# A change to a kernel

A Trainium2 kernel in Tile. Each change is traced through the code before it is run; then its result is given, and at the end why.

## The reference

~~~python
import numpy as np
import jax
import jax.numpy as jnp
def _softmax(x, axis=-1):
    return jax.nn.softmax(x, axis=axis)
def _gelu(x):
    return jax.nn.gelu(x, approximate=True)
def _silu(x):
    return jax.nn.silu(x)
def _sigmoid(x):
    return jax.nn.sigmoid(x)
def _layernorm(x, axis=-1, eps=1e-5):
    m = jnp.mean(x, axis=axis, keepdims=True)
    v = jnp.var(x, axis=axis, keepdims=True)
    return (x - m) / jnp.sqrt(v + eps)
def _scatter_add(tgt, idx, src, axis=0):
    return tgt.at[idx].add(src)
def _segment_sum(src, seg, n):
    return jax.ops.segment_sum(src, seg, n)
kernel_name = 'mk_rec_standalone_d1_rec_18f4fe'
def setup_inputs(seed: int = 0):
    np.random.seed(seed)
    _w = jnp.asarray
    def _rec_inputs():
        import jax
        import jax.numpy as jnp
        _rk = jax.random.key(seed)
        r_inputs = 7.22013e-05 + 1.00017 * jax.random.normal(jax.random.fold_in(_rk, 1), (4096, 32, 64), jnp.float32)
        return r_inputs
    r_inputs = _rec_inputs()
    def _L0_rec_setup():
        import jax, jax.numpy as jnp
        import numpy as np
        key = jax.random.key(seed)
        k1, k2 = jax.random.split(key)
        B, F, D = (4096, 32, 64)
        P = F * (F - 1) // 2
        inputs = jax.random.normal(k1, (B, F, D), dtype=jnp.float32)
        W = jax.random.normal(k2, (P, D, D), dtype=jnp.float32) * 0.05
        return {'inputs': inputs, 'W': W}
    _L0_rec_all = _L0_rec_setup()
    _L0_rec_in = {k: v for k, v in _L0_rec_all.items() if k in ('W', )}
    del _L0_rec_all
    return {
        "r_inputs": r_inputs,
        "L0_rec_W": _L0_rec_in["W"],
    }
def reference(r_inputs, L0_rec_W):
    import jax
    import jax.numpy as jnp
    def _L0_rec_ref(inputs, W):
        import jax, jax.numpy as jnp
        import numpy as np
        F = inputs.shape[1]
        idx_i, idx_j = np.triu_indices(F, k=1)
        vi = inputs[:, idx_i, :]
        vj = inputs[:, idx_j, :]
        vidots = jnp.einsum('bpd,pde->bpe', vi, W)
        return vidots * vj
    y = _L0_rec_ref(r_inputs, L0_rec_W)
    return y
~~~

## The kernel

This version passes the check below.

~~~python
from contextlib import ExitStack
import concourse.bass as bass
import concourse.tile as tile
from concourse import mybir
from concourse.masks import make_identity
from concourse._compat import with_exitstack
F32 = mybir.dt.float32
@with_exitstack
def kernel_body(
    ctx: ExitStack,
    tc: tile.TileContext,
    x: bass.AP,
    w: bass.AP,
    out: bass.AP,
):
    nc = tc.nc
    B, F, D = x.shape
    P = 128
    assert 2 * D == P and B % P == 0
    NT = B // P
    NP = F * (F - 1) // 2
    E2 = D // 2
    BANK = 512
    CH = BANK // E2
    p0 = [i * (F - 1) - i * (i - 1) // 2 for i in range(F)]
    groups = [
        [(0, 3)],
        [(3, 5), (5, 7)],
        [(7, 9), (9, 11)],
        [(11, 14), (14, 17)],
        [(17, 20), (20, 23), (23, 26), (26, 29), (29, 31)],
    ]
    RUN = max(b - a for g in groups for a, b in g) + 1
    cap = max(p0[g[-1][1]] - p0[g[0][0]] for g in groups)
    cuts = [*range(0, NP, P), NP]
    wrows = list(zip(cuts[:-1], cuts[1:]))
    NX = 3
    const = ctx.enter_context(tc.tile_pool(name="const", bufs=1))
    rpool = ctx.enter_context(tc.tile_pool(name="rpool", bufs=1))
    ppool = ctx.enter_context(tc.tile_pool(name="ppool", bufs=2))
    xpool = ctx.enter_context(tc.tile_pool(name="xpool", bufs=NX))
    xtpool = ctx.enter_context(tc.tile_pool(name="xtpool", bufs=6))
    opool = ctx.enter_context(tc.tile_pool(name="opool", bufs=3))
    psum = ctx.enter_context(tc.tile_pool(name="psum", bufs=3, space=bass.MemoryType.PSUM))
    tpsum = ctx.enter_context(tc.tile_pool(name="tpsum", bufs=2, space=bass.MemoryType.PSUM))
    ident = const.tile([P, P], F32, tag="ident", name="ident")
    make_identity(nc, ident)
    xs = {}
    def load_x(t: int, eng):
        xs[t] = xpool.tile([P, F + 1, D], F32, tag="xs", name=f"xs_{t}")
        nc.gpsimd.memset(xs[t][:, 0, :], 0.0)
        eng.dma_start(out=xs[t][:, 1:, :], in_=x[t * P : (t + 1) * P])
    wflat = w.rearrange("p d e -> p (d e)")
    raw = {}
    wT = [
        const.tile([P, b - a, E2], F32, tag=f"w{c}", name=f"wT_{c}")
        for c, (a, b) in enumerate(wrows)
    ]
    EP = 8
    EU = BANK // P
    def load_w(c: int):
        a, b = wrows[c]
        raw[c] = rpool.tile([P, D * D], F32, tag="raw", name=f"raw_{c}")
        nc.sync.dma_start(out=raw[c][: b - a, :], in_=wflat[a:b])
    def turn_w(c: int, k: int, copy):
        r = wrows[c][1] - wrows[c][0]
        rp = ppool.tile([P, EP, 2, D], F32, tag="rp", name=f"rp_{c}_{k}")
        src = raw[c][:r, :].rearrange("p (d h e) -> p e h d", h=2, d=D)
        copy(rp[:r], src[:, k * EP : (k + 1) * EP])
        if k == E2 // EP - 1 and c + 1 < len(wrows):
            load_w(c + 1)
        for u in range(0, EP, EU):
            e0 = k * EP + u
            pt = tpsum.tile([P, EU, P], F32, tag="pt", name=f"ptw_{c}_{e0}")
            for n in range(EU):
                nc.tensor.transpose(
                    pt[:, n, :r],
                    rp[:r, u + n].rearrange("p h d -> p (h d)"),
                    ident[:r, :r],
                )
            nc.scalar.copy(
                wT[c][:, :, e0 : e0 + EU], pt[:, :, :r].rearrange("p e r -> p r e")
            )
    def turn_x(t: int, a: int, b: int):
        pt = tpsum.tile([P, RUN, P], F32, tag="pt", name=f"ptx_{t}_{a}")
        for n in range(b - a + 1):
            nc.tensor.transpose(
                pt[:, n, :],
                xs[t][:, a + n : a + n + 2, :].rearrange("p f d -> p (f d)"),
                ident,
            )
        xT = xtpool.tile([P, RUN, P], F32, tag="xT", name=f"xT_{t}_{a}")
        nc.scalar.copy(xT[:, : b - a + 1, :], pt[:, : b - a + 1, :])
        return xT
    load_x(0, nc.scalar)
    load_w(0)
    for t in range(1, NX):
        load_x(t, nc.sync)
    blocks = [(t, g) for g in range(len(groups)) for t in range(NX)]
    blocks += [(t, g) for t in range(NX, NT) for g in range(len(groups))]
    steps = [
        (t, g, r, i, c0, min(CH, F - 1 - i - c0))
        for t, g in blocks
        for r in groups[g]
        for i in range(*r)
        for c0 in range(0, F - 1 - i, CH)
    ]
    AHEAD = 6
    due: dict = {}
    seen = set()
    for s, (t, g, r, i, c0, m) in enumerate(steps):
        if (t, r) not in seen:
            seen.add((t, r))
            due.setdefault(max(0, s - AHEAD), []).append(("x", t, r))
        for c, (a, b) in enumerate(wrows):
            if c and a < p0[i] + c0 + m and c not in seen:
                seen.add(c)
                for k in range(E2 // EP):
                    due.setdefault(s - 18 + 4 * k, []).append(("w", c, k))
    engines = [nc.vector.tensor_copy, nc.gpsimd.tensor_copy, nc.scalar.copy, nc.vector.tensor_copy]
    for k in range(E2 // EP):
        turn_w(0, k, engines[k])
    xT = {}
    ot = None
    for s, (t, g, r, i, c0, m) in enumerate(steps):
        for what, *args in due.get(s, ()):
            if what == "x":
                tt, rr = args
                xT[tt, rr] = turn_x(tt, *rr)
            else:
                turn_w(*args, nc.gpsimd.tensor_copy)
        base, end = p0[groups[g][0][0]], p0[groups[g][-1][1]]
        pa = p0[i] + c0
        if pa == base:
            ot = opool.tile([P, cap, D], F32, tag="ot", name=f"ot_{t}_{g}")
        ps = psum.tile([P, 2, CH, E2], F32, tag="ps", name=f"ps_{s}")
        for c, (a, b) in enumerate(wrows):
            lo, hi = max(pa, a), min(pa + m, b)
            if lo < hi:
                for h in range(2):
                    rows = slice(h * D, (h + 1) * D)
                    nc.tensor.matmul(
                        ps[:, h, lo - pa : hi - pa, :],
                        xT[t, r][rows, i - r[0] + 1 - h, :],
                        wT[c][rows, lo - a : hi - a, :],
                        start=True,
                        stop=True,
                    )
        o = pa - base
        j = i + 1 + c0
        nc.vector.tensor_mul(
            ot[:, o : o + m, :].rearrange("p m (h e) -> p m h e", h=2),
            ps[:, :, :m, :].rearrange("p h m e -> p m h e"),
            xs[t][:, j + 1 : j + 1 + m, :].rearrange("p m (h e) -> p m h e", h=2),
        )
        if pa + m == end:
            nc.sync.dma_start(
                out=out[t * P : (t + 1) * P, base:end, :],
                in_=ot[:, : end - base, :],
            )
            if g == len(groups) - 1 and t + NX < NT:
                load_x(t + NX, nc.sync)
_INS = ["r_inputs", "L0_rec_W"]
_OUTS = [((4096, 496, 64), "float32")]
def kernel(**inputs):
    import numpy as _np
    import concourse.bacc as _bacc
    import concourse.tile as _tile
    from concourse import mybir as _mybir
    from concourse.bass_utils import run_bass_kernel_spmd as _run
    nc = _bacc.Bacc("TRN2", target_bir_lowering=False, num_devices=1)
    arrays, args = {}, []
    for name in _INS:
        a = _np.ascontiguousarray(inputs[name])
        arrays[f"in_{name}_dram"] = a
        args.append(nc.dram_tensor(f"in_{name}_dram", a.shape, _mybir.dt.from_np(a.dtype), kind="ExternalInput").ap())
    for i, (shape, dtype) in enumerate(_OUTS):
        dt = _mybir.dt.from_np(_np.dtype(dtype))
        args.append(nc.dram_tensor(f"out_{i}_dram", shape, dt, kind="ExternalOutput").ap())
    with _tile.TileContext(nc) as tc:
        kernel_body(tc, *args)
    r = _run(nc, [arrays], core_ids=[0])
    return r.results[0]["out_0_dram"]
~~~

## The check

Each version is built for the chip and then run in the instruction-level simulator with its race detector on. The run must end, and the outputs must be finite and agree with the reference within bounds. A version can fail by a data race, a semaphore race, a deadlock, NaN or inf, wrong values, a read of memory that it has not written, or a refusal by the build. The simulator fills memory that was never written with NaN and refuses most reads of bytes that still belong to an earlier tile. Tile gives a tile its slot at its first write; tiles of one tag take their slots in the order in which the code first writes them, while other ready work may be reordered; a deadlock over slots is found when the kernel is built.

## Change 1, to the kernel above

~~~diff
--- before.py
+++ after.py
@@ -16,150 +16,159 @@
     nc = tc.nc
     B, F, D = x.shape
     P = 128
-    assert 2 * D == P and B % P == 0
-    NT = B // P
+    NB = 2
+    assert 2 * D == P and B % (NB * P) == 0
+    NBLK = B // (NB * P)
     NP = F * (F - 1) // 2
     E2 = D // 2
     BANK = 512
     CH = BANK // E2
+    RUN = 2 * BANK // P
     p0 = [i * (F - 1) - i * (i - 1) // 2 for i in range(F)]
-    groups = [
-        [(0, 3)],
-        [(3, 5), (5, 7)],
-        [(7, 9), (9, 11)],
-        [(11, 14), (14, 17)],
-        [(17, 20), (20, 23), (23, 26), (26, 29), (29, 31)],
-    ]
-    RUN = max(b - a for g in groups for a, b in g) + 1
-    cap = max(p0[g[-1][1]] - p0[g[0][0]] for g in groups)
+    groups = [(0, 3), (3, 7), (7, 11), (11, 17), (17, F - 1)]
+    cap = max(p0[b] - p0[a] for a, b in groups)
+    aside = (1, 3, 5, 7, 9, 11, 13)
     cuts = [*range(0, NP, P), NP]
     wrows = list(zip(cuts[:-1], cuts[1:]))
-    NX = 3
     const = ctx.enter_context(tc.tile_pool(name="const", bufs=1))
-    rpool = ctx.enter_context(tc.tile_pool(name="rpool", bufs=1))
-    ppool = ctx.enter_context(tc.tile_pool(name="ppool", bufs=2))
-    xpool = ctx.enter_context(tc.tile_pool(name="xpool", bufs=NX))
-    xtpool = ctx.enter_context(tc.tile_pool(name="xtpool", bufs=6))
+    xpool = ctx.enter_context(tc.tile_pool(name="xpool", bufs=2))
+    xtpool = ctx.enter_context(tc.tile_pool(name="xtpool", bufs=4))
+    tpool = ctx.enter_context(tc.tile_pool(name="tpool", bufs=3))
     opool = ctx.enter_context(tc.tile_pool(name="opool", bufs=3))
-    psum = ctx.enter_context(tc.tile_pool(name="psum", bufs=3, space=bass.MemoryType.PSUM))
-    tpsum = ctx.enter_context(tc.tile_pool(name="tpsum", bufs=2, space=bass.MemoryType.PSUM))
+    psum = ctx.enter_context(tc.tile_pool(name="psum", bufs=4, space=bass.MemoryType.PSUM))
     ident = const.tile([P, P], F32, tag="ident", name="ident")
     make_identity(nc, ident)
     xs = {}
-    def load_x(t: int, eng):
-        xs[t] = xpool.tile([P, F + 1, D], F32, tag="xs", name=f"xs_{t}")
-        nc.gpsimd.memset(xs[t][:, 0, :], 0.0)
-        eng.dma_start(out=xs[t][:, 1:, :], in_=x[t * P : (t + 1) * P])
+    def rows_of(dram: bass.AP, blk: int) -> bass.AP:
+        return dram[blk * NB * P : (blk + 1) * NB * P]
+    def new_x(blk: int):
+        xs[blk] = xpool.tile([P, 1 + NB * F, D], F32, tag="xs", name=f"xs_{blk}")
+        nc.gpsimd.memset(xs[blk][:, 0, :], 0.0)
+    def load_x(blk: int, eng, k0: int = 0, k1: int = NB):
+        src = rows_of(x, blk).rearrange("(p k) f d -> p (k f) d", k=NB)
+        eng.dma_start(out=xs[blk][:, 1 + k0 * F : 1 + k1 * F, :], in_=src[:, k0 * F : k1 * F, :])
     wflat = w.rearrange("p d e -> p (d e)")
     raw = {}
     wT = [
         const.tile([P, b - a, E2], F32, tag=f"w{c}", name=f"wT_{c}")
         for c, (a, b) in enumerate(wrows)
     ]
-    EP = 8
-    EU = BANK // P
+    EU = 2 * BANK // P
+    NU = E2 // EU
     def load_w(c: int):
         a, b = wrows[c]
-        raw[c] = rpool.tile([P, D * D], F32, tag="raw", name=f"raw_{c}")
+        raw[c] = opool.tile([P, D * D], F32, tag="ot", name=f"raw_{c}")
         nc.sync.dma_start(out=raw[c][: b - a, :], in_=wflat[a:b])
-    def turn_w(c: int, k: int, copy):
+    def order_w(c: int, k: int, copy):
         r = wrows[c][1] - wrows[c][0]
-        rp = ppool.tile([P, EP, 2, D], F32, tag="rp", name=f"rp_{c}_{k}")
+        rp = tpool.tile([P, EU, 2, D], F32, tag="tmp", name=f"rp_{c}_{k}")
         src = raw[c][:r, :].rearrange("p (d h e) -> p e h d", h=2, d=D)
-        copy(rp[:r], src[:, k * EP : (k + 1) * EP])
-        if k == E2 // EP - 1 and c + 1 < len(wrows):
-            load_w(c + 1)
-        for u in range(0, EP, EU):
-            e0 = k * EP + u
-            pt = tpsum.tile([P, EU, P], F32, tag="pt", name=f"ptw_{c}_{e0}")
-            for n in range(EU):
-                nc.tensor.transpose(
-                    pt[:, n, :r],
-                    rp[:r, u + n].rearrange("p h d -> p (h d)"),
-                    ident[:r, :r],
-                )
-            nc.scalar.copy(
-                wT[c][:, :, e0 : e0 + EU], pt[:, :, :r].rearrange("p e r -> p r e")
+        copy(rp[:r], src[:, k * EU : (k + 1) * EU])
+        return rp
+    def turn_w(c: int, k: int, rp, copy):
+        r = wrows[c][1] - wrows[c][0]
+        pt = psum.tile([P, EU, P], F32, tag="ps", name=f"ptw_{c}_{k}")
+        for n in range(EU):
+            nc.tensor.transpose(
+                pt[:, n, :r], rp[:r, n].rearrange("p h d -> p (h d)"), ident[:r, :r]
             )
-    def turn_x(t: int, a: int, b: int):
-        pt = tpsum.tile([P, RUN, P], F32, tag="pt", name=f"ptx_{t}_{a}")
-        for n in range(b - a + 1):
+        copy(wT[c][:, :, k * EU : (k + 1) * EU], pt[:, :, :r].rearrange("p e r -> p r e"))
+    def turn_x(blk: int, k: int, q: int, copy):
+        pt = psum.tile([P, RUN, P], F32, tag="ps", name=f"ptx_{blk}_{k}_{q}")
+        for n in range(RUN):
+            s = k * F + q * RUN + n
             nc.tensor.transpose(
-                pt[:, n, :],
-                xs[t][:, a + n : a + n + 2, :].rearrange("p f d -> p (f d)"),
-                ident,
+                pt[:, n, :], xs[blk][:, s : s + 2, :].rearrange("p f d -> p (f d)"), ident
             )
-        xT = xtpool.tile([P, RUN, P], F32, tag="xT", name=f"xT_{t}_{a}")
-        nc.scalar.copy(xT[:, : b - a + 1, :], pt[:, : b - a + 1, :])
+        xT = xtpool.tile([P, RUN, P], F32, tag="xT", name=f"xT_{blk}_{k}_{q}")
+        copy(xT, pt)
         return xT
-    load_x(0, nc.scalar)
-    load_w(0)
-    for t in range(1, NX):
-        load_x(t, nc.sync)
-    blocks = [(t, g) for g in range(len(groups)) for t in range(NX)]
-    blocks += [(t, g) for t in range(NX, NT) for g in range(len(groups))]
     steps = [
-        (t, g, r, i, c0, min(CH, F - 1 - i - c0))
-        for t, g in blocks
-        for r in groups[g]
-        for i in range(*r)
+        (g, i, c0, min(CH, F - 1 - i - c0))
+        for g, (a, b) in enumerate(groups)
+        for i in range(a, b)
         for c0 in range(0, F - 1 - i, CH)
     ]
-    AHEAD = 6
+    NS = len(steps)
+    first = {}
+    for s, (_, i, _, _) in enumerate(steps):
+        first.setdefault(i, s)
+    AHEAD = 4
     due: dict = {}
-    seen = set()
-    for s, (t, g, r, i, c0, m) in enumerate(steps):
-        if (t, r) not in seen:
-            seen.add((t, r))
-            due.setdefault(max(0, s - AHEAD), []).append(("x", t, r))
-        for c, (a, b) in enumerate(wrows):
-            if c and a < p0[i] + c0 + m and c not in seen:
-                seen.add(c)
-                for k in range(E2 // EP):
-                    due.setdefault(s - 18 + 4 * k, []).append(("w", c, k))
-    engines = [nc.vector.tensor_copy, nc.gpsimd.tensor_copy, nc.scalar.copy, nc.vector.tensor_copy]
-    for k in range(E2 // EP):
-        turn_w(0, k, engines[k])
-    xT = {}
+    for t in range(NBLK * NB):
+        for q in range(F // RUN):
+            at = t * NS + (first[q * RUN - 1] if q else 0) - AHEAD
+            due.setdefault(max(0, at), []).append(("x", t // NB, t % NB, q))
+    for c, at in enumerate([None, (2, 4, 5, 7), (9, 11, 13, 15), (20, 22, 25, 28)]):
+        for k in range(NU) if c else ():
+            due.setdefault(at[k], []).append(("w", c, k))
+    LATE = 6
+    new_x(0)
+    load_x(0, nc.scalar, 0, 1)
+    load_w(0)
+    load_w(1)
+    load_x(0, nc.sync, 1, NB)
+    load_w(2)
+    new_x(1)
+    load_x(1, nc.sync)
+    v, p, a = nc.vector.tensor_copy, nc.gpsimd.tensor_copy, nc.scalar.copy
+    xT = {(0, 0, 0): turn_x(0, 0, 0, v)}
+    due[0] = [d for d in due[0] if d != ("x", 0, 0, 0)]
+    rps = [order_w(0, k, copy) for k, copy in ((0, v), (1, p))]
+    turn_w(0, 0, rps[0], a)
+    rps.append(order_w(0, 2, v))
+    turn_w(0, 1, rps[1], a)
+    rps.append(order_w(0, 3, v))
+    turn_w(0, 2, rps[2], v)
+    turn_w(0, 3, rps[3], a)
+    load_w(3)
     ot = None
-    for s, (t, g, r, i, c0, m) in enumerate(steps):
+    for s in range(NBLK * NB * NS):
+        t, st = divmod(s, NS)
+        blk, kt = divmod(t, NB)
+        g, i, c0, m = steps[st]
+        if st == LATE and kt == 0 and blk and blk + 1 < NBLK:
+            new_x(blk + 1)
+            load_x(blk + 1, nc.scalar)
         for what, *args in due.get(s, ()):
             if what == "x":
-                tt, rr = args
-                xT[tt, rr] = turn_x(tt, *rr)
+                xT[tuple(args)] = turn_x(*args, a)
             else:
-                turn_w(*args, nc.gpsimd.tensor_copy)
-        base, end = p0[groups[g][0][0]], p0[groups[g][-1][1]]
+                c, k = args
+                turn_w(c, k, order_w(c, k, (v, p)[k % 2]), a)
+        base, end = p0[groups[g][0]], p0[groups[g][1]]
         pa = p0[i] + c0
         if pa == base:
             ot = opool.tile([P, cap, D], F32, tag="ot", name=f"ot_{t}_{g}")
         ps = psum.tile([P, 2, CH, E2], F32, tag="ps", name=f"ps_{s}")
-        for c, (a, b) in enumerate(wrows):
-            lo, hi = max(pa, a), min(pa + m, b)
+        for c, (lo, hi) in enumerate(wrows):
+            lo, hi = max(pa, lo), min(pa + m, hi)
             if lo < hi:
                 for h in range(2):
-                    rows = slice(h * D, (h + 1) * D)
+                    n = i + 1 - h
                     nc.tensor.matmul(
                         ps[:, h, lo - pa : hi - pa, :],
-                        xT[t, r][rows, i - r[0] + 1 - h, :],
-                        wT[c][rows, lo - a : hi - a, :],
+                        xT[blk, kt, n // RUN][h * D : (h + 1) * D, n % RUN, :],
+                        wT[c][h * D : (h + 1) * D, lo - wrows[c][0] : hi - wrows[c][0], :],
                         start=True,
                         stop=True,
                     )
         o = pa - base
-        j = i + 1 + c0
-        nc.vector.tensor_mul(
-            ot[:, o : o + m, :].rearrange("p m (h e) -> p m h e", h=2),
-            ps[:, :, :m, :].rearrange("p h m e -> p m h e"),
-            xs[t][:, j + 1 : j + 1 + m, :].rearrange("p m (h e) -> p m h e", h=2),
-        )
+        j = 1 + kt * F + i + 1 + c0
+        dst = ot[:, o : o + m, :].rearrange("p m (h e) -> p m h e", h=2)
+        src = ps[:, :, :m, :].rearrange("p h m e -> p m h e")
+        xj = xs[blk][:, j : j + m, :].rearrange("p m (h e) -> p m h e", h=2)
+        if i in aside and c0 == 0:
+            tmp = tpool.tile([P, CH, 2, E2], F32, tag="tmp", name=f"tmp_{s}")
+            nc.scalar.copy(tmp, src)
+            nc.gpsimd.tensor_mul(dst, tmp, xj)
+        else:
+            nc.vector.tensor_mul(dst, src, xj)
         if pa + m == end:
             nc.sync.dma_start(
-                out=out[t * P : (t + 1) * P, base:end, :],
+                out=rows_of(out, blk).rearrange("(p k) n d -> p k n d", k=NB)[:, kt, base:end, :],
                 in_=ot[:, : end - base, :],
             )
-            if g == len(groups) - 1 and t + NX < NT:
-                load_x(t + NX, nc.sync)
 _INS = ["r_inputs", "L0_rec_W"]
 _OUTS = [((4096, 496, 64), "float32")]
 def kernel(**inputs):
~~~

### Trace

1. The hunks, in order.
   - Constants: `NB = 2`, `NBLK` = 16, `RUN` = 8, flat `groups`, new `aside`.
   - Pools: `rpool`, `ppool` and `tpsum` are gone; `xpool` has 2 slots, `xtpool` 4, `tpool` 3, `opool` 3, `psum` 4.
   - `load_x` and `new_x`: `xs` becomes [128, 65, 64], for block 0 filled in part loads.
   - `load_w`: `raw` moves to `opool` under tag "ot".
   - `order_w`, `turn_w`: `rp` uses tag "tmp", and `pt` uses tag "ps".
   - `turn_x`: fixed runs of 8, tag "ps".
   - Schedule: new `steps`, `due`, `LATE` and an explicit preamble.
   - Main loop: new xT indices, the aside path through `tmp`, and a new output rearrangement.

2. SBUF space per partition. The four `wT` tiles hold 3 × 16384 + 112 × 32 × 4 = 63488 B. `ident` takes 512. `xs` takes 2 × 65 × 256 = 33280. `xT` takes 4 × 4096 = 16384. "tmp" takes 3 × 4096 = 12288. With p0[3] = 90, p0[7] = 196, p0[11] = 286, p0[17] = 391 and 496 at the end, `cap` is 106, so "ot" takes 3 × 27136 = 81408. The sum is 207360 B against about 208 KiB = 212992 B, so it fits. Each "ps" tile is 4096 B, two banks; four fill exactly eight banks.

3. Do the new field indices name the right data? Slot s of xT holds `xs[s]` on partitions 0–63 and `xs[s+1]` on 64–127. For h = 0, n = i + 1 gives `xs[kF+i+1]`, field i of row k. For h = 1, n = i, whose upper half is also `xs[kF+i+1]`. The last slot is 32 + 31 = 63 and reads up to index 64 of 65. Slot 0 reads the zero row written by `new_x`. For j, `1 + kt * F + i + 1 + c0` is field i+1+c0. The DRAM views of x and out both use "(p k)" with k = 2, so rows agree.

4. Are the early reads covered by the partial load? `turn_x(0, 0, 0, v)` reads indices 0 to 8, inside the memset row and the first half load [1, 33). For k = 0, q = 3 the highest index is 32, inside the same load. This closes.

5. Matmul outputs and operands. `ps[:, h, ...]` holds 512 fp32 per h, so one bank. Two weight chunks in one bank write disjoint columns with `start=True`; the PSUM page of the Trainium skill says this clears bits, not data, and neither group accumulates afterwards. The aside path copies PSUM with ScalarE into SBUF, then GpSimd multiplies SBUF operands only, which is legal. For i up to 13, 31 − i is at least 18, so m = 16 and `tmp` is full.

6. Step numbering. Rows i = 0 to 14 have two chunks and 15 to 30 one, so NS = 46. Step 0 is (i=0, c0=0), step 1 (0, 16), step 2 (1, 0), step 3 (1, 16), step 4 (2, 0), step 5 (2, 16), step 6 (3, 0), step 7 (3, 16). xT turns fall at 10, 26, 34 and 42. With four slots, the turn at 42 replaces q = 0 of the same t, last used at i = 7, so xT rotates without a cycle. Chunk 1 of the weights is due at steps 2, 4, 5, 7, before step 8 (i = 4, p0 = 118) reaches row 128.

7. Does tag "ot" rotate? First writes in code order are raw_0, raw_1, raw_2, then raw_3 from `load_w(3)` before the loop, then ot_0_0. raw_0 is read by four `order_w(0, k)` calls in the preamble, so its slot goes to raw_3. The three slots now hold raw_1, raw_2 and raw_3. ot_0_0 is first written by the VectorE `tensor_mul` of step 0. The earliest slot to come back is that of raw_1, whose last reader is `order_w(1, 3)`, due at step 7. raw_2 is read until step 15 and raw_3 until step 28.

8. Can the four readers of raw_1 be moved ahead of step 0's multiply? Ready work may be reordered, so this is followed through the other tags. Step 0 and step 1 matmuls fill ps_0 and ps_1; both wait for multiplies into ot_0_0. `order_w(1, 0)` writes rp_1_0, and ptw_1_0 takes a PSUM slot and frees it after the ScalarE copy. ps_2 is filled, the aside copy moves it to tmp_2 and frees it; tmp_2 then waits on the GpSimd multiply into ot_0_0. ps_3 is filled and held. Live PSUM tiles: ps_0, ps_1, ps_3.

9. Continuing, rp_1_1 and ptw_1_1 (step 4) can pass through the fourth slot. ps_4 then takes it and is held. At step 5, rp_1_2 can be written, but ptw_1_2 needs a "ps" slot, and ps_0, ps_1, ps_3 and ps_4 all wait for ot_0_0. Does `order_w(1, 3)` need that PSUM tile? Its rp_1_3 is of tag "tmp", and tmp_6 of step 6 (i = 3 is in `aside`) comes before it in the tag's order. tmp_6 is written from ps_6, which stands behind ptw_1_2 and ps_5 in tag "ps". So rp_1_3 can never be written.

10. The cycle is then: ot_0_0 waits for raw_1's release; that waits for `order_w(1, 3)`; that waits for tmp_6, ps_6 and ptw_1_2; those wait for a PSUM slot held by ps_0; ps_0 waits for the multiply into ot_0_0. Keeping plain code order on VectorE only closes it sooner.

11. Remaining places. `new_x(2)` at t = 2, step 6 takes the slot of block 0, whose last reads are at t = 1, earlier in code. The preamble's rps rotate through three "tmp" slots, with rps[0] used by `turn_w(0, 0)` before rps[3] is written. Neither adds a fault.

12. Weighing: indices, space and operand legality hold. The slot cycle on tag "ot" with three slots, three outstanding raw tiles and an output tile first written before any is released does not depend on timing and survives the permitted reordering. It should be found while the kernel is built, before any value is computed. The forecast is a deadlock.

Verdict before the run: it deadlocks (chance of passing: 4 in 100).

### Result

The version deadlocked.

~~~text
DeadlockException: Deadlock detected!
Tile xs_2_844 (needed by I-846, InstDMACopy from kernel.py::49) is waiting for a slot of tag 'xs' of pool 'xpool' (bufs=2); all of that tag's slots are held by xs_0_82, xs_1_92.
Tile ptw_1_2_205 (needed by I-206, InstMatmult from kernel.py::72) is waiting for a slot of tag 'ps' of pool 'psum' (bufs=4); all of that tag's slots are held by ps_0_157, ps_1_161, ps_3_183, ps_4_199.
Tile ot_0_0_156 (needed by I-182, InstTensorTensor from kernel.py::164) is waiting for a slot of tag 'ot' of pool 'opool' (bufs=3); all of that tag's slots are held by raw_1_87, raw_2_90, raw_3_154.
If the tiles on a line above must be live at the same time, raise bufs= for their tag or give some of them another tag.
  line 189, in kernel: with _tile.TileContext(nc) as tc:
~~~

## Trying a fix

Step 10 found this fault. The message's "ot" line shows `ot_0_0` behind `raw_1`, `raw_2`, `raw_3`; its "ps" line shows `ptw_1_2` behind `ps_0`, `ps_1`, `ps_3`, `ps_4`. The repair must write `raw_3` only after `order_w(1, 3)`, leaving `raw_0`'s slot to outputs.

~~~diff
--- before.py
+++ after.py
@@ -122,5 +122,4 @@
     turn_w(0, 2, rps[2], v)
     turn_w(0, 3, rps[3], a)
-    load_w(3)
     ot = None
     for s in range(NBLK * NB * NS):
@@ -137,4 +136,6 @@
                 c, k = args
                 turn_w(c, k, order_w(c, k, (v, p)[k % 2]), a)
+                if (c, k) == (1, NU - 1):
+                    load_w(3)
         base, end = p0[groups[g][0]], p0[groups[g][1]]
         pa = p0[i] + c0
~~~

`ot_0_0` takes `raw_0`'s slot and `ot_0_1` reuses it after step 5. At step 7 `raw_3` takes `raw_1`'s slot, well before its first reader at step 20. `ot_0_2` at step 14 follows `ot_0_1`, and `raw_2` is free after step 15. In code order every tag now finds a slot released earlier, and the SBUF total stays 207360 B. The remaining risk is a fault in addressing or values that the deadlock hid. Chance of passing: 90 in 100.

The patched version passed the check.

The run passed, so the deadlock is gone; the patched version was not run on a chip. The patch cures the fault by moving `load_w(3)` behind the last reader of `raw_1`. It gives up chunk 3's load before the loop. In code order the outputs still share one "ot" slot until `raw_2` is released at step 15, so `ot_0_1` waits for the store of `ot_0_0`. The call could also stand later, before step 20. The "must" of the try is too strict for the place of the call in the code: at the end of step 6, behind the first write of `ot_0_1`, Tile would itself hold the load until `order_w(1, 3)` has read `raw_1`. That placement was not run.

## Why change 1 failed

The deciding rule is given with the check: a slot goes out at a tile's first write, and within a tag in code order, so `ot_0_0` stands behind `raw_3` and gets no slot until `raw_1` is released, although the last reader of `raw_1` itself stands behind work that waits for `ot_0_0`.

In the earlier kernel, `raw` had its own `rpool`, so no output tile waited for its slot, and the transposes had `tpsum`, so they never waited for the slot of a `ps` tile.

On a chip. The build stops while the instructions are being ordered, so no program exists and nothing reaches a chip.

The trace in hindsight. Step 7 decided it: its order of first writes gives the printed holders, with ot_0_0 waiting. It names step 0's VectorE multiply as the first write in code order; the message instead names a waiting InstTensorTensor, which by its number, just before ps_3_183, is likely step 2's GpSimd multiply, listed as waiting in step 8. Steps 8 and 9 settled whether reordering could escape, and their held and waiting PSUM tiles match the message. The message does not print the "tmp" link through tmp_6 to rp_1_3; it rests on the code. Step 11 did not foresee the xs_2 line, but that slot returns once the loop advances: the patched version leaves the "xs" lines as they were and passes. The trace named no second fault, and the run showed none.

To carry over. When staging tiles move into the tag of output tiles, list the tag's first writes in code order and find each holder's last reader. If that reader comes after the first output write and no slot is left over, follow the other shared tags to see whether it can still run ahead.
